# Order of the weight prefetches in the sync engine's per-batch queue, where one head group hands over to the next

A Trainium2 kernel in raw Bass, reviewed for correctness before it was run.

## The reference

~~~python
import numpy as np
import jax
import jax.numpy as jnp
def _softmax(x, axis=-1):
    return jax.nn.softmax(x, axis=axis)
def _gelu(x):
    return jax.nn.gelu(x, approximate=True)
def _silu(x):
    return jax.nn.silu(x)
def _sigmoid(x):
    return jax.nn.sigmoid(x)
def _layernorm(x, axis=-1, eps=1e-05):
    m = jnp.mean(x, axis=axis, keepdims=True)
    v = jnp.var(x, axis=axis, keepdims=True)
    return (x - m) / jnp.sqrt(v + eps)
def _scatter_add(tgt, idx, src, axis=0):
    return tgt.at[idx].add(src)
def _segment_sum(src, seg, n):
    return jax.ops.segment_sum(src, seg, n)
kernel_name = 'mk_xattn_seq_d1_seqx_r2_822750'
def setup_inputs(seed: int=0):
    np.random.seed(seed)
    _w = jnp.asarray
    def _rec_inputs():
        import jax
        import jax.numpy as jnp
        _rk = jax.random.key(seed)
        x = -0.0002928 + 1 * jax.random.normal(jax.random.fold_in(_rk, 1), (16, 512, 512), jnp.float32)
        _lenS = 512 - jax.random.randint(jax.random.fold_in(_rk, 7), (16,), 0, max(1, 512 // 4) + 1, jnp.int32)
        _lenS2 = 512 - jax.random.randint(jax.random.fold_in(_rk, 8), (16,), 0, max(1, 512 // 4) + 1, jnp.int32)
        _ctx_1024P = jax.random.normal(jax.random.fold_in(_rk, 11), (16, 16, 512), jnp.float32)
        _ctx_1024c = jax.random.dirichlet(jax.random.fold_in(_rk, 511), 0.3 * jnp.ones((16,), jnp.float32), (16, 512))
        _ctx_1024t = jnp.einsum('bsk,bkd->bsd', _ctx_1024c, _ctx_1024P)
        _ctx_1024t = _ctx_1024t * jax.lax.rsqrt(jnp.mean(jnp.square(_ctx_1024t)) + 1e-12) * 0.953939
        ctx_1024 = -1.39393e-06 + 0.999914 * (_ctx_1024t + 0.3 * jax.random.normal(jax.random.fold_in(_rk, 611), (16, 512, 512), jnp.float32))
        _validS = jnp.arange(512)[None, :] < _lenS[:, None]
        _validS2 = jnp.arange(512)[None, :] < _lenS2[:, None]
        _causal = jnp.tril(jnp.ones((512, 512), dtype=bool))
        mask_Bx1xSxS2_fk1 = jnp.where(jnp.broadcast_to(_validS2[:, None, None, :], (16, 1, 512, 512)), 1.0, 0.0).astype(jnp.float32)
        return (x, ctx_1024, mask_Bx1xSxS2_fk1)
    x, ctx_1024, mask_Bx1xSxS2_fk1 = _rec_inputs()
    def _L0_xattn_setup():
        import jax, jax.numpy as jnp
        import numpy as np
        B, S, D = (2, 1024, 512)
        H, DH = (16, 64)
        LN_EPS = 1e-05
        key = jax.random.key(seed)
        ks = jax.random.split(key, 12)
        scale = 1.0 / np.sqrt(D)
        inp = {'q': jax.random.normal(ks[0], (B, S, D), jnp.float32), 'k': jax.random.normal(ks[1], (B, S, D), jnp.float32), 'v': jax.random.normal(ks[2], (B, S, D), jnp.float32), 'mask': (jax.random.uniform(ks[3], (B, 1, S, S)) < 0.9).astype(jnp.float32), 'Wq': jax.random.normal(ks[4], (D, H * DH), jnp.float32) * scale, 'bq': jnp.zeros((H * DH,), jnp.float32), 'Wk': jax.random.normal(ks[5], (D, H * DH), jnp.float32) * scale, 'bk': jnp.zeros((H * DH,), jnp.float32), 'Wv': jax.random.normal(ks[6], (D, H * DH), jnp.float32) * scale, 'bv': jnp.zeros((H * DH,), jnp.float32), 'Wo': jax.random.normal(ks[7], (H * DH, D), jnp.float32) * scale, 'bo': jnp.zeros((D,), jnp.float32), 'gamma': jnp.ones((D,), jnp.float32), 'beta': jnp.zeros((D,), jnp.float32)}
        return inp
    _L0_xattn_all = _L0_xattn_setup()
    _L0_xattn_in = {k: v for k, v in _L0_xattn_all.items() if k in ('Wq', 'bq', 'Wk', 'bk', 'Wv', 'bv', 'Wo', 'bo', 'gamma', 'beta')}
    del _L0_xattn_all
    return {'x': x, 'ctx_1024': ctx_1024, 'mask_Bx1xSxS2_fk1': mask_Bx1xSxS2_fk1, 'L0_xattn_Wq': _L0_xattn_in['Wq'], 'L0_xattn_bq': _L0_xattn_in['bq'], 'L0_xattn_Wk': _L0_xattn_in['Wk'], 'L0_xattn_bk': _L0_xattn_in['bk'], 'L0_xattn_Wv': _L0_xattn_in['Wv'], 'L0_xattn_bv': _L0_xattn_in['bv'], 'L0_xattn_Wo': _L0_xattn_in['Wo'], 'L0_xattn_bo': _L0_xattn_in['bo'], 'L0_xattn_gamma': _L0_xattn_in['gamma'], 'L0_xattn_beta': _L0_xattn_in['beta']}
def reference(x, ctx_1024, mask_Bx1xSxS2_fk1, L0_xattn_Wq, L0_xattn_bq, L0_xattn_Wk, L0_xattn_bk, L0_xattn_Wv, L0_xattn_bv, L0_xattn_Wo, L0_xattn_bo, L0_xattn_gamma, L0_xattn_beta):
    import jax
    import jax.numpy as jnp
    def _L0_xattn_ref(q, k, v, mask, Wq, bq, Wk, bk, Wv, bv, Wo, bo, gamma, beta):
        import jax, jax.numpy as jnp
        import numpy as np
        B, S, D = (2, 1024, 512)
        H, DH = (16, 64)
        LN_EPS = 1e-05
        b, s, _ = q.shape
        Q = (q @ Wq + bq).reshape(b, s, H, DH).transpose(0, 2, 1, 3)
        K = (k @ Wk + bk).reshape(b, s, H, DH).transpose(0, 2, 1, 3)
        V = (v @ Wv + bv).reshape(b, s, H, DH).transpose(0, 2, 1, 3)
        scores = jnp.einsum('bhqd,bhkd->bhqk', Q, K) / jnp.sqrt(jnp.float32(DH))
        scores = scores * mask
        attn = jax.nn.softmax(scores, axis=-1)
        ctx = jnp.einsum('bhqk,bhkd->bhqd', attn, V)
        ctx = ctx.transpose(0, 2, 1, 3).reshape(b, s, H * DH)
        out = ctx @ Wo + bo
        x = q + out
        mu = jnp.mean(x, axis=-1, keepdims=True)
        var = jnp.var(x, axis=-1, keepdims=True)
        return (x - mu) * jax.lax.rsqrt(var + LN_EPS) * gamma + beta
    x = _L0_xattn_ref(x, ctx_1024, ctx_1024, mask_Bx1xSxS2_fk1, L0_xattn_Wq, L0_xattn_bq, L0_xattn_Wk, L0_xattn_bk, L0_xattn_Wv, L0_xattn_bv, L0_xattn_Wo, L0_xattn_bo, L0_xattn_gamma, L0_xattn_beta)
    return x
_drawn_inputs = setup_inputs
def setup_inputs(seed=0):
    import zlib
    import numpy as np
    out = dict(_drawn_inputs(seed))
    spreads = {'L0_xattn_bq': (0.0, 0.35),
     'L0_xattn_bk': (0.0, 2.0),
     'L0_xattn_bv': (0.0, 0.1),
     'L0_xattn_bo': (0.0, 0.1),
     'L0_xattn_gamma': (1.0, 0.2),
     'L0_xattn_beta': (0.0, 0.1)}
    factors = {}
    for name, (base, spread) in spreads.items():
        noise = np.random.default_rng([zlib.crc32(name.encode()), seed]).standard_normal(out[name].shape)
        drawn = base * np.exp(spread * noise) if base else spread * noise
        out[name] = jnp.asarray(drawn.astype(out[name].dtype))
    for name, factor in factors.items():
        out[name] = (out[name] * factor).astype(out[name].dtype)
    return out
~~~

## The kernel before

This version deadlocked:

~~~text
DeadlockException: Deadlock detected!
simulate(): machine quiescent with 60 timeline(s) still parked — deadlock:
  core 0 I-2462: parked on DeviceAcquire { device: Engine { engine: PE, component: WAIT_STAGE }, role: OTHER, parts: DeviceParts { mask: 65535, mode: 0 } }
  core 0 I-2462: parked on SemWait { wait: SyncWait { sync_type: semaphore, id: 148, ant_name: Some("pT_split"), wait_mode: sem_ge_imm, wait_value: Some(491), wait_reg: None }, receive_overhead_ns: 29 }
  core 0 I-2463: parked on DeviceAcquire { device: Engine { engine: PE, component: WAIT_STAGE }, role: OTHER, parts: DeviceParts { mask: 65535, mode: 0 } }
  core 0 I-2464: parked on DeviceAcquire { device: Engine { engine: PE, component: WAIT_STAGE }, role: OTHER, parts: DeviceParts { mask: 65535, mode: 0 } }
  core 0 I-2465: parked on DeviceAcquire { device: Engine { engine: PE, component: WAIT_STAGE }, role: OTHER, parts: DeviceParts { mask: 65535, mode: 0 } }
  core 0 I-2466: parked on DeviceAcquire { device: Engine { engine: PE, component: WAIT_STAGE }, role: OTHER, parts: DeviceParts { mask: 65535, mode: 0 } }
  core 0 I-2467: parked on DeviceAcquire { device: Engine { engine: PE, component: WAIT_STAGE }, role: OTHER, parts: DeviceParts { mask: 65535, mode: 0 } }
  core 0 I-2468: parked on DeviceAcquire { device: Engine { engine: PE, component: WAIT_STAGE }, role: OTHER, parts: DeviceParts { mask: 65535, mode: 0 } }
[cut]
~~~

~~~python
from contextlib import ExitStack
import concourse.bass as bass
from concourse import mybir
F32 = mybir.dt.float32
F32R = mybir.dt.float32r
ALU = mybir.AluOpType
ACT = mybir.ActivationFunctionType
P = 128
B, S, D = 16, 512, 512
H, DH = 16, 64
GROUPS = 2
GH = H // GROUPS
GW = GH * DH
PAIRS = GH // 2
QT, KT, DT = S // P, S // P, D // P
SCORE_SCALE = 1.0 / 8.0
LN_EPS = 1e-05
RAW_SLOTS = 4
ROW_TILES = QT + KT
SPLIT_TILES = ROW_TILES + KT
LAST = GROUPS * B - 1
DMA = 16
SCORE_BANKS, PT_BANKS, CTX_BANKS = 2, 2, 1
FILL_PARTS = {"Q": DT, "K": DT, "V": DT, "O": PAIRS, "X": 1, "C": 1}
FILL_BANKS = 3
FILL_BANK = dict(zip(
    "O0 O1 O2 Q2 K2 O3 Q3 X0 K3 X1 X2 X3 C0 C1 Q0 C2 C3 K0 V0 Q1 K1 V1 V2 V3".split(),
    (1, 2, 0, 2, 1, 0, 2, 1, 0, 2, 1, 0, 2, 1, 0, 2, 1, 2, 0, 1, 2, 1, 2, 0)))
def whole(*names):
    return [(name[0], int(name[1]), part) for name in names for part in range(FILL_PARTS[name[0]])]
def some(name, *parts):
    return [(name[0], int(name[1]), part) for part in parts]
SCHEDULE = [
    (some("O0", 0, 1, 2) + some("O1", 0, 1, 2) + some("O2", 0) + some("O0", 3) + some("O1", 3) + some("O2", 1),
     (1, 2, 2, 2, 1, 1, 1, 0)),
    (some("O2", 2, 3) + whole("Q2", "K2"), (2, 2, 2, 2, 1, 1, 0, 0)),
    (whole("O3", "Q3"), (1, 2, 2, 2, 1, 0, 0, 0)),
    (whole("X0", "K3", "X1", "X2", "X3", "C0"), (2, 2, 2, 1, 0, 1, 1, 0)),
    (whole("C1", "Q0", "C2", "C3"), (2, 2, 1, 1, 0, 1, 0, 0)),
    (whole("K0") + some("V0", 0, 1, 2), (1, 2, 2, 2, 0, 0, 0, 0)),
    (whole("Q1", "K1"), (1, 2, 2, 2, 1, 0, 0, 0)),
    (some("V1", 0, 1, 2) + some("V2", 0, 1, 2) + some("V0", 3) + some("V1", 3) + some("V3", 0, 1) + some("V2", 3) +
     some("V3", 2, 3), (1, 2, 2, 1, 1, 3, 2, 1)),
]
PARTS = {}
for _slot, (_parts, _counts) in enumerate(SCHEDULE):
    assert sum(_counts) == len(_parts)
    for _step, _count in enumerate(_counts):
        PARTS[_slot, _step], _parts = _parts[:_count], _parts[_count:]
LN_STEPS = {
    (1, 4): ("stats", 0), (1, 6): ("stats", 1), (2, 0): ("aggregate", 0), (2, 1): ("stats", 2), (2, 2): ("aggregate", 1),
    (2, 5): ("center", 0), (2, 6): ("stats", 3), (2, 7): ("center", 1), (3, 0): ("aggregate", 2),
    (3, 1): ("aggregate", 3), (5, 5): ("center", 2), (5, 6): ("center", 3),
    (7, 0): ("scale", 0), (7, 1): ("scale", 1), (7, 2): ("scale", 2), (7, 3): ("scale", 3)}
PROLOGUE_FILLS = [("X", t) for t in range(QT)] + [("Q", 0), ("Q", 1)] + [("C", t) for t in range(KT)] + \
    [("K", 0), ("K", 1)] + [("V", t) for t in range(KT)]
def is_ahead(kind, k):
    return kind in "XCV" or (kind in "KQ" and k < 2)
def parts_of(slot, step, start, end):
    return [p for p in PARTS[slot, step] if not (p[0] == "O" and start) and not (is_ahead(p[0], p[1]) and end)]
def fills(slot, step, start, end):
    return [(kind, k) for kind, k, part in parts_of(slot, step, start, end) if part == FILL_PARTS[kind] - 1]
WEIGHT_ORDER = ("qkvo", "vqko")
WEIGHTS_AT = {(1, 7): ("v", 0), (2, 5): ("v", 1), (3, 0): ("q", 0), (3, 5): ("q", 1), (4, 0): ("k", 0), (4, 5): ("k", 1)}
OUT_WEIGHTS_AT = {(4, 4): ("o", 0), (5, 4): ("o", 1)}
def weights_at(g, slot, step, first, last):
    table = WEIGHTS_AT if last and g < GROUPS - 1 else OUT_WEIGHTS_AT if first and g > 0 else {}
    return [table[slot, step]] if (slot, step) in table else []
def weight_no(g, w, half):
    return 8 * g + 2 * WEIGHT_ORDER[g].index(w) + half + 1
def cross_attention(nc, x, c, mask, wq, bq, wk, bk, wv, bv, wo, bo, gamma, beta, out):
    ctx = ExitStack()
    with ctx:
        def sb(name, shape, dt=F32):
            return ctx.enter_context(nc.sbuf_tensor(name, shape, dt))
        def ps(name, shape):
            return ctx.enter_context(nc.psum_tensor(name, shape, F32))
        def sem(name):
            return ctx.enter_context(nc.semaphore(name))
        partial = nc.dram_tensor("partial", (B, S, D), F32, kind="Internal").ap()
        w_hi = {w: sb(f"w{w}_hi", [P, DT, GW], F32R) for w in "qkv"}
        w_lo = {w: sb(f"w{w}_lo", [P, DT, GW], F32R) for w in "qkv"}
        w_hi["o"] = sb("wo_hi", [P, PAIRS, D], F32R)
        w_lo["o"] = sb("wo_lo", [P, PAIRS, D], F32R)
        xT = {t: (sb(f"{t}T_hi", [P, DT, S], F32R), sb(f"{t}T_lo", [P, DT, S], F32R)) for t in "cx"}
        q_stack = sb("q_stack", [P, 2, 2, S], F32R)
        k_twice = sb("k_twice", [P, 2, 2, 2, S], F32R)
        v_sb = sb("v_sb", [P, KT, 2 * GW], F32R)
        mask_sb = sb("mask_sb", [P, QT, S])
        acc = sb("acc", [P, QT, D])
        raw = sb("raw", [P, RAW_SLOTS, D])
        probs = sb("probs", [P, 2, QT, S])
        pT_hi = sb("pT_hi", [P, KT, S], F32R)
        pT_lo = sb("pT_lo", [P, KT, S], F32R)
        ctxT_hi = sb("ctxT_hi", [P, PAIRS, S], F32R)
        ctxT_lo = sb("ctxT_lo", [P, PAIRS, S], F32R)
        ctxT = sb("ctxT", [P, S])
        gamma_b, beta_b, bo_b = sb("gamma_b", [P, D]), sb("beta_b", [P, D]), sb("bo_b", [P, D])
        ident = sb("ident", [P, P])
        bias_col = {n: sb(f"b{n}_col", [P, GROUPS * PAIRS]) for n in "qkv"}
        row_max, neg_max = sb("row_max", [P, 2, QT]), sb("neg_max", [P, 2, QT])
        row_sum, inv_sum = sb("row_sum", [P, 2, QT]), sb("inv_sum", [P, 2, QT])
        w_stage = sb("w_stage", [P, DT // 2, GW])
        stats, moments = sb("stats", [P, QT, 6]), sb("moments", [P, QT, 2])
        eps4, half4 = sb("eps4", [P, QT]), sb("half4", [P, QT])
        var_eps, rstd = sb("var_eps", [P, QT]), sb("rstd", [P, QT])
        score_ps = ps("score_ps", [P, SCORE_BANKS, S])
        pT_ps = ps("pT_ps", [P, PT_BANKS, S])
        ctx_ps = ps("ctx_ps", [P, S])
        fill_ps = ps("fill_ps", [P, FILL_BANKS, S])
        bias_in = sem("bias_in")
        rows_in = sem("rows_in")
        consts_set = sem("consts_set")
        w_in = [sem(f"w_in{i}") for i in range(5)]
        w_rounded = sem("w_rounded")
        w_split = sem("w_split")
        raw_in = [sem(f"raw_in{r}") for r in range(RAW_SLOTS)]
        mask_in = [sem(f"mask_in{q}") for q in range(QT)]
        acc_in = [sem(f"acc_in{q}") for q in range(QT)]
        stored = [sem(f"stored{q}") for q in range(QT)]
        x_ready = sem("x_ready")
        v_ready = sem("v_ready")
        tile_hi = sem("tile_hi")
        tile_lo = sem("tile_lo")
        qk_ready = {w: sem(f"{w}_ready") for w in "QK"}
        qk_hi = {w: sem(f"{w}_hi") for w in "QK"}
        qk_lo = {w: sem(f"{w}_lo") for w in "QK"}
        k_dup = [[sem(f"k_dup{i}{a}") for a in "ab"] for i in range(2)]
        s_ready = sem("s_ready")
        masked = sem("masked")
        max_negated = sem("max_negated")
        exp_done = sem("exp_done")
        sum_inverted = sem("sum_inverted")
        p_ready = sem("p_ready")
        t_ready = sem("t_ready")
        pT_hi_done = sem("pT_hi_done")
        pT_split = sem("pT_split")
        pv_ready = sem("pv_ready")
        ctx_crossed = sem("ctx_crossed")
        ctx_added = sem("ctx_added")
        ctx_hi_done = sem("ctx_hi_done")
        ctx_split = sem("ctx_split")
        out_ready = sem("out_ready")
        acc_added = sem("acc_added")
        bo_added = sem("bo_added")
        stats_done = sem("stats_done")
        moments_done = sem("moments_done")
        eps_added = sem("eps_added")
        rstd_done = sem("rstd_done")
        centered = sem("centered")
        normed = sem("normed")
        waits_passed = sem("waits_passed")
        def tile_no(n, kind, k):
            return n * SPLIT_TILES + "XCV".index(kind) * KT + k + 1
        def pair_no(n, p):
            return n * PAIRS + p + 1
        def out_no(n, q):
            return n * QT + q + 1
        def fill_read(n, kind, k):
            if kind in "XCV":
                return tile_lo, tile_no(n, kind, k)
            if kind in "KQ":
                return qk_lo[kind], pair_no(n, k)
            return acc_added, out_no(n, k)
        def batch_of(it, kind, k):
            if kind == "O":
                return it - 1
            return it + 1 if is_ahead(kind, k) else it
        def weight_place(g, w, half):
            no = weight_no(g, w, half)
            if g == 0 and w in "qkv":
                i = (no - 1) % 4
                return probs[:, i // 2, 2 * (i % 2):2 * (i % 2) + 2, :], w_in[i], ((no - 1) // 4 + 1) * DMA
            return w_stage[:, :, :], w_in[4], (no - weight_no(0, "v", 1)) * DMA
        def group_of(g, kind, k, first, last):
            if kind == "O":
                return g - first
            return g + (is_ahead(kind, k) and last)
        def batches(eng, body):
            for g in range(GROUPS):
                body(g, 0, True, False)
                with eng.Fori(1, B - 1) as b:
                    body(g, b, False, False)
                body(g, B - 1, False, True)
        def wait_alone(eng, semaphore, value):
            eng.wait_ge(semaphore, value)
            if not isinstance(value, int):
                eng.sem_inc(waits_passed, 1)
        def head_at(it, h):
            if h < GH:
                return it, h
            return (None, None) if isinstance(it, int) and it == LAST else (it + 1, h - GH)
        def columns_of(kind, half, tile):
            return xT[kind.lower()][half][:, :, tile * P:(tile + 1) * P]
        def v_part(tile, half):
            view = v_sb[:, tile, :].rearrange("p (j a e) -> p j a e", a=4, e=DH)
            return view[:, :, 1:3, :] if half else view[:, :, 0:4:3, :]
        block = ctx.enter_context(nc.Block())
        @block.sync
        def _(sp):
            def load_raw(n, b, j):
                if not (isinstance(n, int) and n * ROW_TILES + j < RAW_SLOTS):
                    sp.wait_ge(x_ready, n * ROW_TILES + j - RAW_SLOTS + 1)
                src, t = (x, j) if j < QT else (c, j - QT)
                sp.dma_start(raw[:, j % RAW_SLOTS, :], src[b, t * P:(t + 1) * P, :]).then_inc(
                    raw_in[j % RAW_SLOTS], DMA)
            def duplicate_keys(n, p):
                sp.wait_ge(qk_lo["K"], pair_no(n, p))
                for ab, (a, z) in ((0, (slice(0, DH), slice(DH, P))), (1, (slice(DH, P), slice(0, DH)))):
                    sp.dma_start(k_twice[z, p % 2, ab, :, :].bitcast(F32),
                                  k_twice[a, p % 2, ab, :, :].bitcast(F32)).then_inc(k_dup[p % 2][ab], DMA)
            def load_mask(n, b, q):
                if not (isinstance(n, int) and n == 0):
                    sp.wait_ge(masked, (n * GH - 1) * QT + q + 1 + SCORE_BANKS)
                sp.dma_start(mask_sb[:, q, :], mask[b, 0, q * P:(q + 1) * P, :]).then_inc(mask_in[q], DMA)
            def load_acc(g, it, b, q):
                if not (isinstance(it, int) and it == 0):
                    sp.wait_ge(stored[q], it * DMA)
                src = (x, partial)[g]
                sp.dma_start(acc[:, q, :], src[b, q * P:(q + 1) * P, :]).then_inc(acc_in[q], DMA)
            def store(g, it, b, q):
                if g == 0:
                    sp.wait_ge(acc_added, out_no(it, q))
                else:
                    sp.wait_ge(normed, (it - B) * QT + q + 1)
                dst = (partial, out)[g]
                sp.dma_start(dst[b, q * P:(q + 1) * P, :], acc[:, q, :]).then_inc(stored[q], DMA)
            def load_weight(g, w, half):
                no = weight_no(g, w, half)
                if g == 0 and w == "v":
                    sp.wait_ge(w_split, no - 4)
                elif weight_no(g, w, half) > weight_no(0, "o", 0):
                    sp.wait_ge(w_split, no - 1)
                cols = slice(g * GW, (g + 1) * GW)
                src = wo[cols, :] if w == "o" else {"q": wq, "k": wk, "v": wv}[w][:, cols]
                src = src.rearrange("(j p) n -> p j n", p=P)[:, 2 * half:2 * half + 2, :]
                place, arrived, _ = weight_place(g, w, half)
                sp.dma_start(place, src).then_inc(arrived, DMA)
            def prologue():
                for j in range(QT):
                    load_raw(0, 0, j)
                load_weight(0, "q", 0)
                load_weight(0, "q", 1)
                load_weight(0, "k", 0)
                load_weight(0, "k", 1)
                for j in range(QT, ROW_TILES):
                    load_raw(0, 0, j)
                load_weight(0, "v", 0)
                load_weight(0, "v", 1)
                for q in range(QT):
                    load_mask(0, 0, q)
                load_weight(0, "o", 0)
                duplicate_keys(0, 0)
                duplicate_keys(0, 1)
                for dst, vec in ((bo_b, bo), (gamma_b, gamma), (beta_b, beta)):
                    sp.dma_start(dst[:, :], vec.partition_broadcast(P)).then_inc(rows_in, DMA)
                load_weight(0, "o", 1)
            def body(g, b, first, last):
                it = b + g * B
                start, end = g == 0 and first, g == GROUPS - 1 and last
                next_b = 0 if last else b + 1
                new_weights = last and not end
                def renew_acc():
                    if not start:
                        for q in range(QT):
                            store(g - first, it - 1, B - 1 if first else b - 1, q)
                    for q in range(QT):
                        load_acc(g, it, b, q)
                if not end:
                    for j in range(RAW_SLOTS):
                        load_raw(it + 1, next_b, j)
                duplicate_keys(it, 2)
                if g == 0:
                    renew_acc()
                if new_weights:
                    for half in range(2):
                        load_weight(g + 1, "v", half)
                    load_weight(g + 1, "q", 0)
                if not end:
                    for j in range(RAW_SLOTS, RAW_SLOTS + 2):
                        load_raw(it + 1, next_b, j)
                duplicate_keys(it, 3)
                if not end:
                    for j in range(RAW_SLOTS + 2, ROW_TILES):
                        load_raw(it + 1, next_b, j)
                if new_weights:
                    for w, half in (("q", 1), ("k", 0), ("k", 1)):
                        load_weight(g + 1, w, half)
                if first and g > 0:
                    for half in range(2):
                        load_weight(g, "o", half)
                if not end:
                    duplicate_keys(it + 1, 0)
                    for q in range(QT):
                        load_mask(it + 1, next_b, q)
                    duplicate_keys(it + 1, 1)
                if g == 1:
                    renew_acc()
            prologue()
            batches(sp, body)
            for q in range(QT):
                store(GROUPS - 1, LAST, B - 1, q)
            for q in range(QT):
                sp.wait_ge(stored[q], GROUPS * B * DMA)
        @block.tensor
        def _(pe):
            def three_products(bank, lhs, rhs, tile, is_first, is_last):
                nc.tensor.matmul(bank, lhs(0, tile), rhs(0, tile), start=is_first, stop=False)
                nc.tensor.matmul(bank, lhs(1, tile), rhs(0, tile), start=False, stop=False)
                return nc.tensor.matmul(bank, lhs(0, tile), rhs(1, tile), start=False, stop=is_last)
            def fill(n, kind, k, part, free):
                is_first, is_last = part == 0, part == FILL_PARTS[kind] - 1
                if is_first and free is not None:
                    pe.wait_ge(*free)
                if kind in "QKVO" and k == 0 and is_first and isinstance(n, int):
                    pe.wait_ge(w_split, weight_no(n // B, kind.lower(), 1))
                bank = fill_ps[:, FILL_BANK[f"{kind}{k}"], :]
                if kind in "XC":
                    j = k if kind == "X" else QT + k
                    pe.wait_ge(raw_in[j % RAW_SLOTS], (n * (ROW_TILES // RAW_SLOTS) + j // RAW_SLOTS + 1) * DMA)
                    for t in range(DT):
                        mm = nc.tensor.transpose(bank[:, t * P:(t + 1) * P], raw[:, j % RAW_SLOTS, t * P:(t + 1) * P],
                                                 ident[:, :])
                    mm.then_inc(x_ready, 1)
                elif kind in "KQ":
                    if k == 0 and is_first:
                        pe.wait_ge(tile_lo, tile_no(n, "X" if kind == "Q" else "C", KT - 1))
                    w = kind.lower()
                    act = xT["x" if kind == "Q" else "c"]
                    mm = three_products(bank, lambda a, t: (w_hi, w_lo)[a][w][:, t, k * P:(k + 1) * P],
                                        lambda r, t: act[r][:, t, :], part, is_first, is_last)
                    if is_last:
                        mm.then_inc(qk_ready[kind], 1)
                elif kind == "V":
                    mm = three_products(bank, lambda a, t: xT["c"][a][:, t, k * P:(k + 1) * P],
                                        lambda r, t: (w_hi, w_lo)[r]["v"][:, t, :], part, is_first, is_last)
                    if is_last:
                        mm.then_inc(v_ready, 1)
                else:
                    if k == 0:
                        pe.wait_ge(ctx_split, n * PAIRS + part + 1)
                    mm = three_products(bank, lambda a, t: (ctxT_hi, ctxT_lo)[a][:, t, k * P:(k + 1) * P],
                                        lambda r, t: (w_hi, w_lo)[r]["o"][:, t, :], part, is_first, is_last)
                    if is_last:
                        mm.then_inc(out_ready, 1)
            def scores(n, h, q):
                par, ab = (h // 2) % 2, h % 2
                if q == 0:
                    pe.wait_ge(qk_lo["Q"], pair_no(n, h // 2))
                    pe.wait_ge(k_dup[par][ab], (n * 2 + h // 4 + 1) * DMA)
                pe.wait_ge(masked, (n * GH + h) * QT + q + 1)
                bank = score_ps[:, q % SCORE_BANKS, :]
                qs = q_stack[:, par, ab, q * P:(q + 1) * P]
                nc.tensor.matmul(bank, qs, k_twice[:, par, ab, 0, :], start=True, stop=False)
                nc.tensor.matmul(bank, qs, k_twice[:, par, ab, 1, :], start=False, stop=True).then_inc(s_ready, 1)
            def transposes(it, h, t):
                if t == 0:
                    pe.wait_ge(p_ready, (it * GH + h + 1) * QT)
                pe.wait_ge(pT_split, (it * GH + h) * KT + t + 1)
                for q in range(QT):
                    mm = nc.tensor.transpose(pT_ps[:, t % PT_BANKS, q * P:(q + 1) * P],
                                             probs[:, h % 2, q, t * P:(t + 1) * P], ident[:, :])
                mm.then_inc(t_ready, 1)
            def values(it, h, t):
                if h == 0 and t == 0:
                    pe.wait_ge(tile_lo, tile_no(it, "V", KT - 1))
                if t == 0:
                    pe.wait_ge(ctx_added, it * GH + h + 1)
                pe.wait_ge(pT_split, (it * GH + h) * KT + t + 1 + PT_BANKS)
                v = v_sb[:, t, h * P:(h + 1) * P]
                nc.tensor.matmul(ctx_ps[:, :], v, pT_hi[:, t, :], start=(t == 0), stop=False)
                mm = nc.tensor.matmul(ctx_ps[:, :], v, pT_lo[:, t, :], start=False, stop=(t == KT - 1))
                if t == KT - 1:
                    mm.then_inc(pv_ready, 1)
            users = {}
            def prologue():
                pe.wait_ge(consts_set, 4)
                for kind, k in PROLOGUE_FILLS:
                    bank = FILL_BANK[f"{kind}{k}"]
                    for part in range(FILL_PARTS[kind]):
                        fill(0, kind, k, part, users.get(bank))
                    users[bank] = fill_read(0, kind, k)
                for h in range(2):
                    for q in range(QT):
                        scores(0, h, q)
            def body(g, b, first, last):
                it = b + g * B
                start, end = g == 0 and first, g == GROUPS - 1 and last
                users.clear()
                users.update((FILL_BANK[f"V{t}"], fill_read(it, "V", t)) for t in range(KT))
                for slot in range(GH):
                    for step in range(8):
                        if step < 4:
                            transposes(it, slot, step)
                        else:
                            values(it, slot, step - 4)
                            n, h = head_at(it, slot + 2)
                            if n is not None:
                                scores(n, h, step - 4)
                        for kind, k, part in parts_of(slot, step, start, end):
                            n = batch_of(it, kind, k)
                            bank = FILL_BANK[f"{kind}{k}"]
                            fill(n, kind, k, part, users[bank])
                            if part == FILL_PARTS[kind] - 1:
                                users[bank] = fill_read(n, kind, k)
            prologue()
            batches(pe, body)
            for q in range(QT):
                bank = FILL_BANK[f"O{q}"]
                for part in range(FILL_PARTS["O"]):
                    fill(LAST, "O", q, part, users[bank])
                users[bank] = fill_read(LAST, "O", q)
        @block.scalar
        def _(act):
            def round_weight(g, w, half):
                place, arrived, value = weight_place(g, w, half)
                act.wait_ge(arrived, value)
                if g > 0 and w == "o" and half == 0:
                    act.wait_ge(out_ready, out_no(g * B - 1, QT - 1))
                nc.scalar.activation(w_hi[w][:, 2 * half:2 * half + 2, :], place, ACT.Copy).then_inc(w_rounded, 1)
            def evacuate(g, n, kind, k):
                bank = fill_ps[:, FILL_BANK[f"{kind}{k}"], :]
                if kind in "XC":
                    act.wait_ge(x_ready, n * ROW_TILES + (k if kind == "X" else QT + k) + 1)
                    nc.scalar.activation(columns_of(kind, 0, k), bank.rearrange("p (t s) -> p t s", t=DT),
                                         ACT.Copy).then_inc(tile_hi, 1)
                elif kind == "V":
                    act.wait_ge(v_ready, n * KT + k + 1)
                    nc.scalar.activation(v_part(k, 0), bank.rearrange("p (j a e) -> p j a e", a=2, e=DH),
                                         ACT.Copy).then_inc(tile_hi, 1)
                elif kind in "KQ":
                    act.wait_ge(qk_ready[kind], pair_no(n, k))
                    col = g * PAIRS + k
                    for ab, part in ((0, slice(0, DH)), (1, slice(DH, P))):
                        dst = k_twice[part, k % 2, ab, 0, :] if kind == "K" else q_stack[part, k % 2, ab, :]
                        last = nc.scalar.activation(dst, bank[part, :], ACT.Identity,
                                                    bias=bias_col[kind.lower()][part, col:col + 1])
                    last.then_inc(qk_hi[kind], 1)
            def exponentials(n, h, half):
                act.wait_ge(max_negated, (n * GH + h) * 2 + half + 1)
                for q in (2 * half, 2 * half + 1):
                    nc.scalar.activation(probs[:, h % 2, q, :], probs[:, h % 2, q, :], ACT.Exp,
                                         bias=neg_max[:, h % 2, q:q + 1],
                                         accum_out=row_sum[:, h % 2, q:q + 1]).then_inc(exp_done, 1)
            def transposed_hi(it, h, t):
                act.wait_ge(t_ready, (it * GH + h) * KT + t + 1)
                nc.scalar.activation(pT_hi[:, t, :], pT_ps[:, t % PT_BANKS, :], ACT.Copy).then_inc(pT_hi_done, 1)
            def cross(it, h):
                act.wait_ge(pv_ready, it * GH + h + 1)
                if h % 2 == 0 and not (isinstance(it, int) and it == 0 and h == 0):
                    act.wait_ge(ctx_split, it * PAIRS + h // 2)
                dst, src = (slice(0, DH), slice(DH, P)) if h % 2 == 0 else (slice(DH, P), slice(0, DH))
                nc.scalar.activation(ctxT[dst, :], ctx_ps[src, :], ACT.Copy).then_inc(ctx_crossed, 1)
            def prologue():
                for n, vec in (("q", bq), ("k", bk), ("v", bv)):
                    with nc.allow_non_contiguous_dma(reason="once, 1024 values to columns"):
                        act.dma_start(bias_col[n][:, :], vec.rearrange("(j p) -> p j", p=P)).then_inc(bias_in, DMA)
                for kind, k in PROLOGUE_FILLS:
                    if k == 0 and kind in "QKV":
                        for half in range(2):
                            round_weight(0, kind.lower(), half)
                    if (kind, k) == ("Q", 0):
                        act.wait_ge(bias_in, 3 * DMA)
                    evacuate(0, 0, kind, k)
                exponentials(0, 0, 0)
                exponentials(0, 0, 1)
                exponentials(0, 1, 0)
                for half in range(2):
                    round_weight(0, "o", half)
            def body(g, b, first, last):
                it = b + g * B
                start, end = g == 0 and first, g == GROUPS - 1 and last
                for slot in range(GH):
                    for step in range(8):
                        if step < 4:
                            transposed_hi(it, slot, step)
                        if step == 0 and slot > 0:
                            cross(it, slot - 1)
                        for at, ahead, half in ((1, 1, 1), (7, 2, 0)):
                            n, h = head_at(it, slot + ahead)
                            if step == at and n is not None:
                                exponentials(n, h, half)
                        for kind, k in fills(slot, step, start, end):
                            evacuate(group_of(g, kind, k, first, last), batch_of(it, kind, k), kind, k)
                        for w, half in weights_at(g, slot, step, first, last):
                            round_weight(g + last, w, half)
                cross(it, GH - 1)
            prologue()
            batches(act, body)
        @block.vector
        def _(dve):
            nc.vector.sem_inc(masked, SCORE_BANKS)
            nc.vector.sem_inc(pT_split, PT_BANKS)
            nc.vector.sem_inc(ctx_added, CTX_BANKS)
            def split_weight(g, w, half):
                dve.wait_ge(w_rounded, weight_no(g, w, half))
                part = slice(2 * half, 2 * half + 2)
                nc.vector.tensor_tensor(w_lo[w][:, part, :], weight_place(g, w, half)[0], w_hi[w][:, part, :],
                                        ALU.subtract).then_inc(w_split, 1)
            def is_late(step, kind):
                return step == 0 or (4 <= step < 7 and kind in "QKO")
            def mask_and_max(n, h, q):
                if h == 0:
                    dve.wait_ge(mask_in[q], (n + 1) * DMA)
                wait_alone(dve, s_ready, (n * GH + h) * QT + q + 1)
                nc.vector.tensor_tensor_reduce(
                    out=probs[:, h % 2, q, :], in0=score_ps[:, q % SCORE_BANKS, :], in1=mask_sb[:, q, :],
                    scale=SCORE_SCALE, scalar=-3.0e38, op0=ALU.mult, op1=ALU.max,
                    accum_out=row_max[:, h % 2, q:q + 1]).then_inc(masked, 1)
            def invert_sums(n, h, half):
                dve.wait_ge(exp_done, (n * GH + h) * QT + 2 * half + 2)
                cols = slice(2 * half, 2 * half + 2)
                nc.vector.reciprocal(inv_sum[:, h % 2, cols], row_sum[:, h % 2, cols]).then_inc(sum_inverted, 1)
            def transposed_lo(it, h, t):
                dve.wait_ge(pT_hi_done, (it * GH + h) * KT + t + 1)
                nc.vector.tensor_tensor(pT_lo[:, t, :], pT_ps[:, t % PT_BANKS, :], pT_hi[:, t, :],
                                        ALU.subtract).then_inc(pT_split, 1)
            def add_context(g, it, h):
                dve.wait_ge(ctx_crossed, it * GH + h + 1)
                part = slice(0, DH) if h % 2 == 0 else slice(DH, P)
                col = g * PAIRS + h // 2
                nc.vector.scalar_tensor_tensor(
                    out=ctxT[part, :], in0=ctx_ps[part, :], scalar=bias_col["v"][part, col:col + 1],
                    in1=ctxT[part, :], op0=ALU.add, op1=ALU.add).then_inc(ctx_added, 1)
            def evacuate(g, n, kind, k):
                bank = fill_ps[:, FILL_BANK[f"{kind}{k}"], :]
                if kind in "KQ":
                    dve.wait_ge(qk_hi[kind], pair_no(n, k))
                    col = g * PAIRS + k
                    for ab, part, other in ((0, slice(0, DH), slice(DH, P)), (1, slice(DH, P), slice(0, DH))):
                        hi = k_twice[part, k % 2, ab, 0, :] if kind == "K" else q_stack[part, k % 2, ab, :]
                        lo = k_twice[part, k % 2, ab, 1, :] if kind == "K" else q_stack[other, k % 2, ab, :]
                        last = nc.vector.scalar_tensor_tensor(
                            out=lo, in0=bank[part, :], scalar=bias_col[kind.lower()][part, col:col + 1], in1=hi,
                            op0=ALU.add, op1=ALU.subtract)
                    last.then_inc(qk_lo[kind], 1)
                elif kind in "XC":
                    dve.wait_ge(tile_hi, tile_no(n, kind, k))
                    nc.vector.tensor_tensor(columns_of(kind, 1, k), bank.rearrange("p (t s) -> p t s", t=DT),
                                            columns_of(kind, 0, k), ALU.subtract).then_inc(tile_lo, 1)
                elif kind == "V":
                    dve.wait_ge(tile_hi, tile_no(n, kind, k))
                    nc.vector.tensor_tensor(v_part(k, 1), bank.rearrange("p (j a e) -> p j a e", a=2, e=DH),
                                            v_part(k, 0), ALU.subtract).then_inc(tile_lo, 1)
                elif kind == "O":
                    dve.wait_ge(out_ready, out_no(n, k))
                    dve.wait_ge(acc_in[k], (n + 1) * DMA)
                    if g == 0:
                        dve.wait_ge(bo_added, n * QT + k + 1)
                    nc.vector.tensor_tensor(acc[:, k, :], bank, acc[:, k, :], ALU.add).then_inc(acc_added, 1)
            def layer_norm(it, operation, q):
                n = it - B
                if operation == "stats":
                    dve.wait_ge(acc_added, out_no(it, q))
                    nc.vector.bn_stats(stats[:, q, :], acc[:, q, :]).then_inc(stats_done, 1)
                elif operation == "aggregate":
                    wait_alone(dve, stats_done, n * QT + q + 1)
                    nc.vector.bn_aggr(moments[:, q, :], stats[:, q, :]).then_inc(moments_done, 1)
                elif operation == "center":
                    dve.wait_ge(moments_done, n * QT + q + 1)
                    nc.vector.scalar_tensor_tensor(
                        out=acc[:, q, :], in0=acc[:, q, :], scalar=moments[:, q, 0:1], in1=gamma_b[:, :],
                        op0=ALU.subtract, op1=ALU.mult).then_inc(centered, 1)
                else:
                    dve.wait_ge(rstd_done, n + 1)
                    dve.wait_ge(centered, n * QT + q + 1)
                    nc.vector.scalar_tensor_tensor(
                        out=acc[:, q, :], in0=acc[:, q, :], scalar=rstd[:, q:q + 1], in1=beta_b[:, :],
                        op0=ALU.mult, op1=ALU.add).then_inc(normed, 1)
            def prologue():
                for kind, k in PROLOGUE_FILLS:
                    if k == 0 and kind in "QKV":
                        for half in range(2):
                            split_weight(0, kind.lower(), half)
                    if (kind, k) == ("Q", 0):
                        dve.wait_ge(bias_in, 3 * DMA)
                    evacuate(0, 0, kind, k)
                for h in range(2):
                    for q in range(QT):
                        mask_and_max(0, h, q)
                    if h == 0:
                        invert_sums(0, 0, 0)
                        invert_sums(0, 0, 1)
                for half in range(2):
                    split_weight(0, "o", half)
                dve.wait_ge(rows_in, 3 * DMA)
            def body(g, b, first, last):
                it = b + g * B
                start, end = g == 0 and first, g == GROUPS - 1 and last
                for slot in range(GH):
                    for step in range(8):
                        ended = [f for at in (step - 1, step) if at >= 0 for f in fills(slot, at, start, end)
                                 if (at < step) == is_late(at, f[0])]
                        if step < 4:
                            transposed_lo(it, slot, step)
                        elif head_at(it, slot + 2)[0] is not None:
                            mask_and_max(*head_at(it, slot + 2), step - 4)
                        if step == 1 and slot > 0:
                            add_context(g, it, slot - 1)
                        n, h = head_at(it, slot + 1)
                        if n is not None and step in (1, 3):
                            invert_sums(n, h, (step - 1) // 2)
                        for kind, k in ended:
                            evacuate(group_of(g, kind, k, first, last), batch_of(it, kind, k), kind, k)
                        for w, half in weights_at(g, slot, step, first, last):
                            split_weight(g + last, w, half)
                        if g == 1 and not first and (slot, step) in LN_STEPS:
                            layer_norm(it - 1, *LN_STEPS[slot, step])
                add_context(g, it, GH - 1)
            prologue()
            batches(dve, body)
            for q in range(QT):
                evacuate(GROUPS - 1, LAST, "O", q)
            for operation in ("stats", "aggregate", "center", "scale"):
                for q in range(QT):
                    layer_norm(LAST, operation, q)
        @block.gpsimd
        def _(pool):
            nc.gpsimd.memset(ident[:, :], 0.0).then_inc(consts_set, 1)
            nc.gpsimd.memset(eps4[:, :], LN_EPS).then_inc(consts_set, 1)
            nc.gpsimd.memset(half4[:, :], -0.5).then_inc(consts_set, 1)
            pool.wait_ge(consts_set, 3)
            nc.gpsimd.affine_select(out=ident[:, :], in_=ident[:, :], compare_op=ALU.not_equal, fill=1.0, base=0,
                                    pattern=[[-1, P]], channel_multiplier=1).then_inc(consts_set, 1)
            def negate_max(n, h, half):
                wait_alone(pool, masked, (n * GH + h) * QT + 2 * half + 2 + SCORE_BANKS)
                cols = slice(2 * half, 2 * half + 2)
                nc.gpsimd.tensor_scalar(neg_max[:, h % 2, cols], row_max[:, h % 2, cols], -1.0, 1.0, ALU.mult,
                                        ALU.mult).then_inc(max_negated, 1)
            def normalize(n, h, half):
                wait_alone(pool, sum_inverted, (n * GH + h) * 2 + half + 1)
                for q in (2 * half, 2 * half + 1):
                    nc.gpsimd.tensor_scalar(probs[:, h % 2, q, :], probs[:, h % 2, q, :], inv_sum[:, h % 2, q:q + 1],
                                            1.0, ALU.mult, ALU.mult).then_inc(p_ready, 1)
            def split_context(it, p):
                i = it * PAIRS + p + 1
                if p == 0 and not (isinstance(it, int) and it == 0):
                    pool.wait_ge(out_ready, out_no(it - 1, QT - 1))
                wait_alone(pool, ctx_added, it * GH + 2 * p + 2 + CTX_BANKS)
                nc.gpsimd.tensor_scalar(ctxT_hi[:, p, :], ctxT[:, :], 1.0, 1.0, ALU.mult,
                                        ALU.mult).then_inc(ctx_hi_done, 1)
                pool.wait_ge(ctx_hi_done, i)
                nc.gpsimd.tensor_tensor(ctxT_lo[:, p, :], ctxT[:, :], ctxT_hi[:, p, :],
                                        ALU.subtract).then_inc(ctx_split, 1)
            def add_bo(it, q):
                pool.wait_ge(acc_in[q], (it + 1) * DMA)
                nc.gpsimd.tensor_tensor(acc[:, q, :], acc[:, q, :], bo_b[:, :], ALU.add).then_inc(bo_added, 1)
            def inverse_deviation(it):
                n = it - B
                pool.wait_ge(moments_done, (n + 1) * QT)
                nc.gpsimd.tensor_tensor(var_eps[:, :], moments[:, :, 1], eps4[:, :], ALU.add).then_inc(eps_added, 1)
                pool.wait_ge(eps_added, n + 1)
                nc.gpsimd.tensor_tensor(rstd[:, :], var_eps[:, :], half4[:, :], ALU.pow).then_inc(rstd_done, 1)
            def prologue():
                for half in range(2):
                    negate_max(0, 0, half)
                for half in range(2):
                    normalize(0, 0, half)
                negate_max(0, 1, 0)
                pool.wait_ge(rows_in, 3 * DMA)
            def body(g, b, first, last):
                it = b + g * B
                start, end = g == 0 and first, g == GROUPS - 1 and last
                for slot in range(GH):
                    for step in range(8):
                        for at, ahead, work, half in ((0, 1, negate_max, 1), (2, 1, normalize, 0),
                                                      (4, 1, normalize, 1), (6, 2, negate_max, 0)):
                            n, h = head_at(it, slot + ahead)
                            if step == at and n is not None:
                                work(n, h, half)
                        if slot == 0 and step == 0 and not start:
                            split_context(it - 1, PAIRS - 1)
                        if slot in (2, 4, 6) and step == 2:
                            split_context(it, slot // 2 - 1)
                        if g == 0 and slot >= 4 and step == 0:
                            add_bo(it, slot - 4)
                        if g == 1 and not first and slot == 4 and step == 0:
                            inverse_deviation(it - 1)
            prologue()
            batches(pool, body)
            split_context(LAST, PAIRS - 1)
            inverse_deviation(LAST)
_INS = ['x', 'ctx_1024', 'mask_Bx1xSxS2_fk1', 'L0_xattn_Wq', 'L0_xattn_bq', 'L0_xattn_Wk', 'L0_xattn_bk',
        'L0_xattn_Wv', 'L0_xattn_bv', 'L0_xattn_Wo', 'L0_xattn_bo', 'L0_xattn_gamma', 'L0_xattn_beta']
def kernel(**inputs):
    import numpy as _np
    import concourse.bacc as _bacc
    from concourse import mybir as _mybir
    from concourse.bass_utils import run_bass_kernel_spmd as _run
    nc = _bacc.Bacc("TRN2", target_bir_lowering=False, num_devices=1, dynamic_dma_scratch_size=1024)
    arrays, args = {}, []
    for name in _INS:
        a = _np.ascontiguousarray(inputs[name])
        arrays[f"in_{name}"] = a
        args.append(nc.dram_tensor(f"in_{name}", a.shape, _mybir.dt.from_np(a.dtype), kind="ExternalInput").ap())
    args.append(nc.dram_tensor("out_0", (B, S, D), F32, kind="ExternalOutput").ap())
    cross_attention(nc, *args)
    r = _run(nc, [arrays], core_ids=[0])
    return r.results[0]["out_0"]
~~~

## The change

The kernel runs cross-attention in two groups of eight heads, and during the last batch of the first group it brings in the second group's V, Q and K weights through one staging buffer. The change issues the two V halves earlier in the sync engine's program: one before the duplication of key pair 2, the other straight after it. Both then come ahead of the store and reload of the accumulator. The loads should be under way by the time the scalar and vector engines reach the steps that round and split them.

~~~diff
--- before.py
+++ after.py
@@ -268,14 +268,16 @@
                         load_acc(g, it, b, q)
                 if not end:
                     for j in range(RAW_SLOTS):
                         load_raw(it + 1, next_b, j)
+                if new_weights:
+                    load_weight(g + 1, "v", 0)
                 duplicate_keys(it, 2)
+                if new_weights:
+                    load_weight(g + 1, "v", 1)
                 if g == 0:
                     renew_acc()
                 if new_weights:
-                    for half in range(2):
-                        load_weight(g + 1, "v", half)
                     load_weight(g + 1, "q", 0)
                 if not end:
                     for j in range(RAW_SLOTS, RAW_SLOTS + 2):
                         load_raw(it + 1, next_b, j)
~~~

## The check

The check is the build for the chip, then a run in the instruction-level simulator with its race detector on. The run must end, and the outputs must be finite and agree with the reference within bounds. The ways it can end:

A. it passes
B. a data race: two accesses to the same memory (SBUF, PSUM or DRAM) that nothing orders, a PSUM bank conflict among them
C. a semaphore race: a wait that different increments can meet, or an increment or clear that is not ordered with a wait and can change what the wait sees
D. deadlock or hang: instructions wait on each other for ever, whether the build finds the cycle, the simulator stops, or the run times out
E. NaN or inf turns up in an output or on the way
F. wrong values: finite, but they differ from the reference by more than the check allows
G. a read of memory that was never written or still holds another tile's data, or an access out of bounds
H. the build refuses the kernel: no space, an operand or instruction that the hardware rules do not allow, or a check of the builder such as low-precision accumulation
I. the chip stops the program with an error

## The review, before the run

**The old hang.** `pT_split >= 491` is `transposes(15, 2, 2)`, since (15·8+2)·4+2+1 = 491. It needs `transposed_lo(15,2,0)`. ACT does not reach the matching copy until `round_weight(1,"v",0)` at step (1,7) is done.

SP had placed that load behind `renew_acc`, whose stores wait for `acc_added >= out_no(14,3)`. O3 of batch 14 finishes on PE at (2,2), which is past the point where PE was stuck. That closes the cycle.

**New SP order in trip 15, wait by wait.**
- v0 has number 9 and waits `w_split >= 8`, met in the prologue. ACT takes it at (1,7).
- `duplicate_keys(15,2)` needs K2. PE ends K2 at (1,5) and DVE evacuates it late, at (1,6), which is before (1,7).
- v1 (10) waits `w_split >= 9`, from DVE at (1,7). It is used at (2,5).
- `renew_acc` needs O3, which DVE evacuates at (2,2), before (2,5). `load_acc` then waits only for store DMAs.
- q0 (11) waits for 10, from (2,5). It is used at (3,0).
- Raw tiles 4 to 7 wait for X0 to X3 on PE, the last at (3,5). X3 is in bank 0 behind K3, which DVE reads at (3,2). PE therefore reaches X3 without q1.
- q1 (12) waits for 11 and is used at (3,5). k0 waits for 12 and is used at (4,0). k1 waits for 13 and is used at (4,5).

No SP wait depends on a step beyond the one that consumes the load behind it. The closest is q1. ACT waits for it at (3,5) while SP waits for X3, also at (3,5), but PE's X3 transpose does not depend on that rounding.

**`w_stage` and `w_in[4]`.** Each load waits until the previous half has been split. The split follows `w_rounded`, so both readers are finished. Only one DMA at a time adds to `w_in[4]`; v0 expects (9−6)·16 = 48, after two o halves. Safe.

**Overwriting live weights.**
- V of batch 15 was evacuated in trip 14.
- Q3 is read by ACT at (2,4) and by DVE at (2,5), before q0 at (3,0).
- K3 is read at (3,2), before k0 at (4,0).
- PE's integer-trip wait `weight_no(n // B, ...)` covers Q0 (12), K0 (14) and V0 (10).

**Trip 16, not reached by the earlier run.** o0 waits for 14 and is used at (4,4). o1 waits for 15 and is used at (5,4). ACT also waits for `out_ready` of O3 of batch 15 before overwriting `w_hi["o"]`. O in the later `Fori` trips has no `w_split` wait, but PE has by then passed `pT_split` increments that follow the split on DVE.

**Accumulator and `partial`.** In group 1 `renew_acc` is last in the SP body. The store of trip 15 waits for `acc_added`. The load for trip 16 waits for `stored[q] >= 256`, so every `partial` row has landed. O of trip 16 expects `acc_in` at 17·16, which matches. The final wait of 512 matches 32 stores per tile.

**Layer norm.** The counts use n = it − 16. `stats_done`, `moments_done`, `centered` and `normed` each rise in q order, four per trip. `rstd_done` gets 15 increments in the loop and one at the end. Pool reads `moments` at slot 4, after the last aggregate at (3,1). `scale` at (7,q) orders the next overwrite of `moments`. No cycle was found at the tail: `split_context(LAST, 3)`, the O fills and the final evacuations follow in order.

**Layout and numerics.** The hi/lo placement in `v_part`, `q_stack` and `k_twice` gives all four products. Bias columns follow `group_of`. Adding the V bias after attention is right because the probabilities sum to one. No shapes or allocations changed, and the earlier version had already built.

**Least trusted place.** The SP queue between `renew_acc` and the q1/k0/k1 loads in trip 15. It is one in-order queue with little slack, and nothing after slot 2 of that trip has run before.

Chances: A 82%, B 4%, C 2%, D 6%, E 1%, F 3%, G 1%, H 0.5%, I 0.5%.

Forecast: A

## The result

The version passed the check.

## Why

**The cycle the earlier run shows.** The number 491 has two owners on PE: `transposes(15,2,2)`, 122·4+2+1, and `values(15,2,0)`, 122·4+0+1+2. The transposes come first in code order, so PE stood there. `pT_split` starts at 2, so the wait needs the 489th split, `transposed_lo(15,2,0)`.

Places in code order, trip 15:
- PE: `transposes(15,2,2)`, then the last part of O3 of batch 14 in the same step.
- ACT: `round_weight(1,"v",0)` at (1,7), then `transposed_hi(15,2,0)` at (2,0).
- DVE: the matching `split_weight` at (1,7), then `transposed_lo(15,2,0)`.
- SP, old order: the stores of `renew_acc`, then the v0 load.

PE waited for DVE, and DVE for ACT. ACT waited for v0's bytes. SP, ahead of that load, waited in `sp.wait_ge(acc_added, out_no(it, q))` for O3, which PE had not finished. The printed log is cut after PE, so the other three places come from the code.

**Why the new order ends.** v0 waits for `w_split >= 8`, met in the prologue, and in this trip only the raw loads stand ahead of it. They need at most `x_ready >= 128`, all from earlier trips. `duplicate_keys(15,2)`, now between v0 and v1, needs K2, which DVE evacuates at (1,6). v1 waits for the split at (1,7). `renew_acc` now waits for O3 at (2,2) with v0 already issued, and nothing up to (2,2) needs a later weight.

**The weights behind it.** q0 is consumed at (3,0), and the waits of `renew_acc` ahead of it need nothing from (3,0) onwards. q1 lies behind raw tile 7, which waits for X3 on PE at (3,5). X3's bank 0 was freed when DVE read K3 at (3,2). PE's own waits up to X3 need no ACT or DVE work behind the q1 rounding. k0 and k1 wait only for the previous split.

A slip here, not run: put q0 behind `duplicate_keys(it, 3)`. On DVE, `split_weight` of q0 at (3,0) comes before the evacuation of K3 at (3,2). SP would wait for `qk_lo["K"] >= 64` from that evacuation, with q0's load behind the wait. DVE would wait for q0. That is a cycle again.

**The staging buffer.** `sp.wait_ge(w_split, no - 1)` keeps one load in flight on `w_stage` and on `w_in[4]`. ACT reads before `w_rounded`, and DVE reads before `w_split`, so both readers are finished. The thresholds are (no−6)·16: 48 and 64 for v0 and v1, 80 to 128 for q and k, 144 and 160 for the second o pair. Without that wait (not run), v1 could overwrite v0 under its readers, and its increments could help to reach 48.

**Weights still in use.** V of batch 15 was evacuated in trip 14. Q3 is read out by (2,5), before q0 at (3,0). K3 is read out by (3,2), before k0 at (4,0). The change moves DMA issue only. The overwrite of `w_hi` and `w_lo` still happens at the same ACT and DVE steps.

**What is not settled.** Two moves were run together. By the code, v0 ahead of `renew_acc` is enough: v1 is first needed at (2,5), after O3 at (2,2), and K2 precedes (1,7) in any case. No run separates these. The pass shows no gain in time either.

## On a chip

The pass does not show that the chip's numbers stay within the bounds. Nothing shown says whether the simulator rounds `F32R` values as the chip does, on which the hi/lo splits rest. Nothing shown gives the running time on a chip.

## The review in hindsight

The forecast was right. The deciding step was to turn `pT_split >= 491` into trip 15, head 2, tile 2, and from there to find v0's load behind a store that waits for O3. The second half of that step was just as needed: walking each SP wait in the new order and comparing the step that satisfies it with the step that consumes the load behind it. This covered q1 behind X3, the pairing with both sides in one step, and gave the reason it holds.

Two small gaps remain. The review took 491 as `transposes(15,2,2)` without noting that `values(15,2,0)` waits for the same number; code order settles it, since PE meets the transposes first. It also did not say which of the two moves breaks the cycle, though its own step numbers contain the answer: v0 at (1,7) lies ahead of O3 at (2,2), and v1 at (2,5) lies after it.

## What to carry to other kernels

When a DMA queue is one in-order program, list each wait in it with the step that satisfies it, and each load with the step that consumes it. A load must not stand behind a wait that is satisfied only after the load's consumer has run. Do this most carefully in the trips that differ from the steady loop: here the hang appeared in the trip that hands over weights, after the trips before it had gone through. When a load is moved, also check that a semaphore whose waits count its transfers one by one, as on `w_in[4]`, still has one transfer in flight, because the Trainium skill's page "DMA: Bandwidth & Descriptors" says that two transfers sharing a semaphore can meet each other's waits.
